# A change to a kernel

A Trainium2 kernel in Tile for eight cores. Each change is traced through the code before it is run; then its result is given, and at the end why.

## The inputs

From the reference program:

~~~python
kernel_name = 'mk_adj_resnorm_d4_adj_64_a9a1d7'
~~~

The reference program's inputs, by name, type and shape, before any split over the cores:

~~~text
x: bfloat16 [8, 2048, 64]
adj: bfloat16 [2048, 2048]
L0_gnn_embedding: bfloat16 [2048, 16]
L0_gnn_weight: bfloat16 [16, 3, 64, 64]
L0_gnn_bias: bfloat16 [16, 64]
L1_gnn_net_params: bfloat16 [8192]
L2_gnn_weight_self: bfloat16 [64, 64]
L2_gnn_weight_neighbor: bfloat16 [64, 64]
L2_gnn_bias: bfloat16 [64]
L3_gnn_weight: bfloat16 [320, 64]
L3_gnn_bias: bfloat16 [64]
~~~

## The kernel

This version passes the check below.

~~~python
import concourse.bass as bass
import concourse.tile as tile
from concourse import mybir
BF = mybir.dt.bfloat16
F32 = mybir.dt.float32
ALU = mybir.AluOpType
ACT = mybir.ActivationFunctionType
BL = (4, 4, 4, 2, 1, 1)
ET = mybir.EngineType
EPS = 1e-5
def input_shard_spec():
    return {"x": (("core_a", "core_b", "hbm"), None, None)}
def kernel(tc, ins, outs):
    nc = tc.nc
    x, adj = ins["x"], ins["adj"]
    emb, w0, b0 = ins["L0_gnn_embedding"], ins["L0_gnn_weight"], ins["L0_gnn_bias"]
    w1 = ins["L1_gnn_net_params"]
    w2s, w2n, b2 = ins["L2_gnn_weight_self"], ins["L2_gnn_weight_neighbor"], ins["L2_gnn_bias"]
    w3, b3 = ins["L3_gnn_weight"], ins["L3_gnn_bias"]
    out = outs[0]
    def bc(ap, axis, n):
        shape = list(ap.shape)
        shape.insert(axis, n)
        return ap.unsqueeze(axis).to_broadcast(shape)
    with tc.tile_pool(name="const", bufs=1) as cp, \
         tc.tile_pool(name="data", bufs=1) as dp, \
         tc.tile_pool(name="work", bufs=3) as wp, \
         tc.tile_pool(name="small", bufs=4) as sp, \
         tc.tile_pool(name="psum", bufs=1, space=bass.MemoryType.PSUM) as pp:
        def mm(o, lhsT, rhs, start):
            nc.tensor.matmul(o, lhsT, rhs, start=start, stop=True, skip_group_check=True)
        def v64(ps):
            return ps.rearrange("p (t f) -> p t f", f=64)
        def big(name):
            return pp.tile([128, 512], F32, tag="big", bufs=5, name=name)
        def wk(name, dt=F32, n=512):
            return pp.tile([128, n], dt, tag="wk", bufs=3, name=name)
        xc = cp.tile([128, 16, 2, 64], BF, name="xc")
        ec = cp.tile([128, 16, 128], BF, name="ec")
        nc.sync.dma_start(ec[:, :, 0:16], emb.rearrange("(t p) d -> p t d", p=128))
        nc.sync.dma_start(xc[:, :, 0, :], x[0].rearrange("(t p) f -> p t f", p=128))
        W = cp.tile([128, 8, 3, 64], BF, name="W")
        Rx = cp.tile([128, 64], BF, name="Rx")
        Re = cp.tile([128, 64], BF, name="Re")
        bt = cp.tile([16, 64], BF, name="bt")
        AT = cp.tile([128, 16, 2048], BF, name="AT")
        xT2 = cp.tile([128, 2048], BF, name="xT2")
        eT = cp.tile([128, 2048], BF, name="eT")
        w0v = w0.rearrange("(j h) k i o -> h k i j o", h=2)
        def loadW(k):
            for h in range(2):
                nc.sync.dma_start(W[h * 64:(h + 1) * 64, :, k, :], w0v[h][k])
        def loadA(k):
            r = slice(b0s[k] * 128, (b0s[k] + BL[k]) * 128)
            nc.sync.dma_start_transpose(AT[:, :, r], adj[r, :])
        b0s = [sum(BL[:k]) for k in range(len(BL))]
        warm = cp.tile([128, 128], BF, name="warm")
        nc.vector.memset(warm[:], 0.0)
        nc.vector.memset(ec[:, 0:8, 16:128], 0.0)
        nc.gpsimd.memset(ec[:, 8:16, 16:128], 0.0)
        loadW(0)
        loadW(2)
        nc.sync.dma_start(bt[:], b0[:, :])
        loadA(0)
        loadW(1)
        for k in range(1, len(BL)):
            loadA(k)
        BD = cp.tile([128, 7, 128], BF, name="BD")
        raw = cp.tile([128, 7, 64], BF, name="raw")
        w1v = w1.rearrange("(l f g) -> f l g", l=2, f=64)
        w3v = w3.rearrange("(k i) o -> i k o", k=5)
        braw = cp.tile([128, 2, 64], BF, name="braw")
        ident = cp.tile([128, 128], BF, name="ident")
        nc.vector.memset(ident[:], 0.0)
        Sel = cp.tile([128, 8, 2, 64], BF, name="Sel")
        nc.vector.memset(Sel[:], 0.0)
        eps = cp.tile([128, 1], F32, name="eps")
        nc.vector.memset(eps[:], EPS)
        wsq = cp.tile([128, 1], F32, name="wsq")
        nc.scalar.activation(wsq[:], eps[:], ACT.Sqrt)
        nc.gpsimd.affine_select(out=ident[:], in_=ident[:], compare_op=ALU.not_equal, fill=1.0,
                                base=0, pattern=[[-1, 128]], channel_multiplier=1)
        nc.gpsimd.affine_select(out=Sel[:], in_=Sel[:], compare_op=ALU.not_equal, fill=1.0, base=0,
                                pattern=[[-2, 8], [-1, 2], [0, 64]], channel_multiplier=1)
        nc.vector.memset(BD[:], 0.0)
        for h in range(2):
            s = slice(h * 64, (h + 1) * 64)
            nc.sync.dma_start(BD[s, 0:2, s], w1v)
            nc.sync.dma_start(raw[s, 0, :], w2n[:, :])
            nc.sync.dma_start(raw[s, 1, :], w2s[:, :])
            nc.sync.dma_start(raw[s, 2:7, :], w3v)
        nc.sync.dma_start(braw[0:1, 0, :], b2[None, :])
        nc.sync.dma_start(braw[0:1, 1, :], b3[None, :])
        def centre(eng, dst, src, S, axis, n):
            eng.scalar_tensor_tensor(dst, bc(S, axis, 64), -1.0 / 64, src, ALU.mult, ALU.add)
        Wx = cp.tile([128, 8, 64], BF, name="Wx")
        Wm = cp.tile([128, 8, 64], BF, name="Wm")
        Wa = cp.tile([128, 8, 64], BF, name="Wa")
        Wd = wp.tile([128, 8, 64], F32, tag="Wd", bufs=1, name="Wd")
        Sw = cp.tile([128, 3, 8], F32, name="Sw")
        Sb = cp.tile([128, 1], F32, name="Sb")
        AX = mybir.AxisListType.X
        def prepR():
            nc.vector.memset(Rx[:], 0.0)
            nc.vector.memset(Re[:], 0.0)
            nc.vector.tensor_scalar(Rx[0:64, :], ident[0:64, 0:64], -1.0 / 64, None, ALU.add)
            nc.vector.tensor_reduce(Sb[0:16, :], bt[:], AX, ALU.add)
            nc.vector.scalar_tensor_tensor(Re[0:16, :], Sb[0:16, :].to_broadcast([16, 64]), -1.0 / 64,
                                           bt[:], ALU.mult, ALU.add)
        def prepWx():
            nc.vector.tensor_tensor(Wd[:], W[:, :, 0, :], W[:, :, 2, :], ALU.subtract)
            nc.vector.tensor_reduce(Sw[:, 0, :], Wd[:], AX, ALU.add)
            centre(nc.vector, Wx[:], Wd[:], Sw[:, 0, :], 2, 8)
        def prepW(k, dst):
            nc.vector.tensor_reduce(Sw[:, k, :], W[:, :, k, :], AX, ALU.add)
            centre(nc.vector, dst[:], W[:, :, k, :], Sw[:, k, :], 2, 8)
        pre = cp.tile([128, 5, 64], F32, name="pre")
        Sp = cp.tile([128, 5], F32, name="Sp")
        Sr = cp.tile([128, 2], F32, name="Sr")
        brow = cp.tile([128, 2, 4, 64], BF, name="brow")
        ones = cp.tile([128, 128], BF, name="ones")
        def prepRest():
            eng = nc.gpsimd
            for h in range(2):
                s = slice(h * 64, (h + 1) * 64)
                eng.tensor_copy(pre[s, 0, :], raw[s, 0, :])
                eng.tensor_tensor(pre[s, 1, :], raw[s, 1, :], ident[s, s], ALU.add)
                eng.tensor_tensor(pre[s, 3, :], raw[s, 3, :], raw[s, 5, :], ALU.add)
                eng.tensor_tensor(pre[s, 4, :], raw[s, 4, :], raw[s, 6, :], ALU.add)
                eng.tensor_tensor(pre[s, 2, :], raw[s, 2, :], pre[s, 4, :], ALU.subtract)
                eng.tensor_tensor(pre[s, 2, :], pre[s, 2, :], ident[s, s], ALU.add)
                eng.tensor_tensor(pre[s, 4, :], pre[s, 4, :], pre[s, 4, :], ALU.add)
            eng.memset(brow[:], 0.0)
            eng.memset(ones[:], 0.0)
            eng.memset(ones[0:1, :], 1.0)
            nc.vector.tensor_reduce(Sp[:], pre[:], AX, ALU.add)
            nc.vector.tensor_reduce(Sr[0:1, :], braw[0:1], AX, ALU.add)
            for h in range(2):
                s = slice(h * 64, (h + 1) * 64)
                centre(nc.vector, BD[s, 2:7, s], pre[s], Sp[s], 2, 5)
            for k in range(2):
                nc.vector.scalar_tensor_tensor(brow[0:1, k], bc(Sr[0:1, k:k + 1].to_broadcast([1, 64]), 1, 4),
                                               -1.0 / 64, bc(braw[0:1, k], 1, 4), ALU.mult, ALU.add)
        E = cp.tile([128, 8, 2048], BF, name="E")
        Ax = dp.tile([128, 16, 2, 64], BF, name="Ax")
        x1 = dp.tile([128, 16, 64], BF, name="x1")
        x2 = dp.tile([128, 16, 64], BF, name="x2")
        x3 = dp.tile([128, 16, 128], BF, name="x3")
        z = dp.tile([128, 16, 64], BF, name="z")
        u = [dp.tile([128, 16, 64], BF, name="u%d" % i) for i in range(4)]
        r3 = z
        xo = dp.tile([128, 4, 256], BF, name="xo")
        xT_2 = dp.tile([128, 16, 128], BF, name="xT_2")
        xT_3 = dp.tile([128, 2048], BF, name="xT_3")
        nc.gpsimd.memset(x3[:, :, 64:128], 0.0)
        ev = E[:, 0:4, :].rearrange("p a b -> p (a b)").rearrange("p (r q) -> p r q", r=8)
        def flat(ap):
            return ap.rearrange("p a b -> p (a b)")
        def ln_stats(ps):
            ss = sp.tile([128, 4], F32, tag="ss", name="ss")
            rs = sp.tile([128, 4], F32, tag="rs", name="rs")
            for t in range(4):
                jk = sp.tile([128, 64], BF, tag="jk", name="jk")
                nc.scalar.activation(jk[:], ps[:, t, :], ACT.Square, scale=0.125,
                                     accum_out=ss[:, t:t + 1])
            return ss, rs
        def ln_apply(ps, dst, st):
            ss, rs = st
            nc.scalar.activation(ss[:], ss[:], ACT.Sqrt, bias=eps[:])
            nc.vector.reciprocal(rs[:], ss[:])
            nc.vector.tensor_tensor(dst, ps, bc(rs[:], 2, 64), ALU.mult)
        def ln_full(y, dst):
            st = sp.tile([128, 4, 6], F32, tag="st", name="st")
            ag = sp.tile([128, 4, 2], F32, tag="ag", name="ag")
            rs = sp.tile([128, 4], F32, tag="rs", name="rs")
            for t in range(4):
                nc.vector.bn_stats(st[:, t, :], y[:, t, :])
            for t in range(4):
                nc.vector.bn_aggr(ag[:, t, :], st[:, t, :])
            nc.scalar.activation(rs[:], ag[:, :, 1], ACT.Sqrt, bias=eps[:])
            nc.vector.reciprocal(rs[:], rs[:])
            nm = sp.tile([128, 4], F32, tag="nm", name="nm")
            nc.vector.scalar_tensor_tensor(nm[:], ag[:, :, 0], -1.0, rs[:], ALU.mult, ALU.mult)
            for t in (0, 1):
                nc.scalar.activation(dst[:, t, :], y[:, t, :], ACT.Identity,
                                     scale=rs[:, t:t + 1], bias=nm[:, t:t + 1])
            nc.gpsimd.tensor_scalar(dst[:, 2, :], y[:, 2, :], ag[:, 2, 0:1], rs[:, 2:3],
                                    ALU.subtract, ALU.mult)
            nc.vector.tensor_scalar(dst[:, 3, :], y[:, 3, :], ag[:, 3, 0:1], rs[:, 3:4],
                                    ALU.subtract, ALU.mult)
        def trblock(src, b, dstT):
            dv = wp.tile([128, 2, 128], BF, tag="xTb", name="xTb") if dstT is None else dstT[:, 2 * b:2 * b + 2, :]
            pt = wk("pt", BF, 256)
            for pr in range(2):
                t = b * 4 + pr * 2
                nc.tensor.transpose(pt[:, pr * 128:(pr + 1) * 128], flat(src[:, t:t + 2, :]), ident[:])
            nc.scalar.copy(dv[:, :, :], pt[:].rearrange("p (a q) -> p a q", q=128))
            return dv
        def projblock(dv, w, udst, b):
            pu = wk("pu")
            for pr in range(2):
                mm(pu[:, pr * 128:(pr + 1) * 128], dv[:, pr, :], BD[:, w, :], pr == 0)
            nc.scalar.copy(udst[:, b * 4:(b + 1) * 4, :], v64(pu[:, 0:256]))
        def dupT(src, n, name):
            pt = wk("pd")
            for t in range(n):
                mm(pt[:, t * 128:(t + 1) * 128], flat(src(t)), ident[:], t == 0)
            o = wp.tile([128, 512], BF, tag="dT", bufs=4, name=name)
            nc.scalar.copy(o[:, 0:n * 128], pt[:, 0:n * 128])
            return o[:, 0:n * 128]
        def newY():
            return wp.tile([128, 8, 512], BF, tag="Y", bufs=4, name="Y")
        def ymul(Y, src, T0, n, cuts=((0, 2, 1), (2, 8, 0))):
            s = slice(T0 * 128, (T0 + n) * 128)
            q = slice((T0 % 4) * 128, (T0 % 4 + n) * 128)
            for (lo, hi, pool) in cuts:
                eng = nc.gpsimd if pool else nc.vector
                eng.tensor_tensor(Y[:, lo:hi, q], E[:, lo:hi, s], bc(src, 1, hi - lo), ALU.mult)
        out0 = []
        def o0g(g):
            return out0[g % 2][:, (g // 2) * 256:(g // 2 + 1) * 256]
        def o0(T):
            return o0g(T // 4)[:, (T % 4) * 64:(T % 4 + 1) * 64]
        def ymm(Y, T0, n, wt):
            for T in range(T0, T0 + n):
                for j in range(8):
                    mm(o0(T), Y[:, j, (T % 4) * 128:(T % 4 + 1) * 128], wt[:, j, :], False)
        def xmm(Y, T):
            st = T in (0, 4)
            if st:
                out0.append(big("out0"))
            mm(o0(T), xT2[:, T * 128:(T + 1) * 128], Rx[:], st)
            mm(o0(T), eT[:, T * 128:(T + 1) * 128], Re[:], False)
            ymm(Y, T, 1, Wx)
        def tr4(src, g, dst):
            pa = wk("pa", BF, 512)
            for t in range(4):
                nc.tensor.transpose(pa[:, t * 128:(t + 1) * 128], src(g * 4 + t), ident[:])
            nc.vector.tensor_copy(dst[:, g * 512:(g + 1) * 512], pa[:])
        def etr(g):
            tr4(lambda t: ec[:, t, :], g, eT)
        def xtr(g):
            tr4(lambda t: flat(xc[:, t]), g, xT2)
        def egroup(g, fill):
            gs = slice(g * 512, (g + 1) * 512)
            xs = xT2[:, gs]
            Y = newY()
            for j in range(8):
                pb = big("pe") if j % 4 == 3 else wk("pe")
                mm(pb[:], flat(Sel[:, j]), eT[:, gs], True)
                if j == 0:
                    if g < 2:
                        etr(2 + g)
                    xtr(g)
                if j == 5 or (j == 2 and g % 2):
                    nc.vector.tensor_copy(E[:, j, gs], pb[:])
                else:
                    nc.scalar.copy(E[:, j, gs], pb[:])
                if j == 1:
                    ymul(Y, xs, g * 4, 4, ((0, 1, 1), (1, 2, 1)))
                if j in (3, 5, 7):
                    lo, hi = {3: (2, 4), 5: (4, 6), 7: (6, 8)}[j]
                    ymul(Y, xs, g * 4, 4, ((lo, hi, 0),))
                if j % 2 == 1 and fill:
                    fill.pop(0)()
            return Y
        def hop1(k):
            ph = wk("hop1")
            n = BL[k]
            for t in range(n):
                T = b0s[k] + t
                for m in range(16):
                    mm(ph[:, t * 64:(t + 1) * 64], AT[:, m, T * 128:(T + 1) * 128], xc[:, m, 0, :],
                       t == 0 and m == 0)
            nc.scalar.copy(Ax[:, b0s[k]:b0s[k] + n], bc(v64(ph[:, 0:n * 64]), 2, 2))
        def dup1(k, Y, cuts=((0, 2, 1), (2, 8, 0))):
            d = dupT(lambda t: Ax[:, b0s[k] + t], BL[k], "AxT")
            ymul(Y, d, b0s[k], BL[k], cuts)
        hop2 = []
        def h2(T, ms):
            hb = T // 8
            st = len(hop2) <= hb
            if st:
                hop2.append(big("hop2"))
            for m in ms:
                mm(hop2[hb][:, (T % 8) * 64:(T % 8 + 1) * 64], AT[:, m, T * 128:(T + 1) * 128],
                   Ax[:, m, 0, :], st)
                st = False
        def hop2old(k):
            for T in range(b0s[k], b0s[k] + BL[k] if k else 0):
                h2(T, range(b0s[k]))
        def hop2new(k):
            for T in range(b0s[k] + BL[k]):
                h2(T, range(b0s[k], b0s[k] + BL[k]))
        def AAxT(g):
            AAx = wp.tile([128, 4, 2, 64], BF, tag="AAx", bufs=4, name="AAx")
            hv = v64(hop2[g // 2][:, (g % 2) * 256:(g % 2 + 1) * 256])
            nc.scalar.activation(AAx[:], bc(hv, 2, 2), ACT.Copy, scale=2.0)
            return AAx
        man = tc.manual_schedule(engines={ET.PE, ET.DVE, ET.Activation, ET.Pool})
        man.__enter__()
        pw = wk("warm")
        for i in range(30):
            mm(pw[:, 0:128], warm[:], warm[:], i == 0)
        etr(0)
        etr(1)
        nc.vector.tensor_copy(xc[:, :, 1, :], xc[:, :, 0, :])
        Yx = [egroup(0, [])]
        prepR()
        prepWx()
        def fills(g):
            return [lambda T=T: xmm(Yx[g], T) for T in range(g * 4, g * 4 + 4)]
        Yx.append(egroup(1, fills(0)))
        Yx.append(egroup(2, fills(1)))
        Yx.append(egroup(3, fills(2)))
        Y1 = []
        def block(k, mid, np=None):
            hop1(k)
            hop2old(k)
            for fn in mid:
                fn()
            if k < 4:
                Y1.append(newY())
            if k < 3:
                dup1(k, Y1[k])
            else:
                dup1(k, Y1[3], ((0, 8, 0),))
            hop2new(k)
        f3 = fills(3)
        block(0, f3[0:2])
        f3[2]()
        f3[3]()
        prepW(1, Wm)
        ymm(Y1[0], 0, 4, Wm)
        block(1, [])
        prepW(2, Wa)
        ymm(Y1[1], 4, 4, Wm)
        block(2, [])
        ymm(Y1[2], 8, 2, Wm)
        block(3, [])
        ymm(Y1[2], 10, 2, Wm)
        block(4, [])
        ymm(Y1[3], 12, 2, Wm)
        block(5, [])
        ORDER = [(0, 0), (0, 1), (0, 2), (0, 3), (1, 0), (1, 1), (1, 2), (2, 0), (3, 0),
                 (1, 3), (2, 1), (3, 1), (2, 2), (3, 2), (2, 3), (3, 3)]
        events = {}
        clock = [0]
        def at(i, fn):
            events.setdefault(i, []).append(fn)
        def run_events():
            for fn in events.pop(clock[0], []):
                fn()
        def hop(src, pre, post, perm=False):
            acc = [None] * 4
            cnt = [0] * 4
            def half(nb):
                return acc[nb][:, 0:256]
            for (mb, nb) in ORDER:
                run_events()
                st = False
                if acc[nb] is None:
                    acc[nb] = big("acc")
                    st = True
                if mb == 0 and pre is not None:
                    pre(nb, half(nb), st)
                    st = False
                for nt in range(4):
                    T = nb * 4 + nt
                    if perm:
                        cols = bass.ds(nb * 512 + nt, 128, step=4)
                    else:
                        cols = slice(T * 128, (T + 1) * 128)
                    for mt in range(4):
                        m = mb * 4 + mt
                        mm(half(nb)[:, nt * 64:(nt + 1) * 64], AT[:, m, cols], src[:, m, :], st)
                        st = False
                cnt[nb] += 1
                if cnt[nb] == 4:
                    post(nb, half(nb))
                clock[0] += 1
        def later(i, src, b, dstT, w, udst, gap=1):
            box = []
            at(i, lambda: box.append(trblock(src, b, dstT)))
            at(i + gap, lambda: projblock(box[0], w, udst, b))
        Y2, dT2 = [], []
        def d2(aa):
            dT2.append(dupT(lambda t: aa[:, t], 4, "AAT"))
        def y2(g, cuts=((0, 2, 1), (2, 8, 0))):
            Y2.append(newY())
            ymul(Y2[g], dT2[g], g * 4, 4, cuts)
        def lnx(g, st):
            ln_apply(v64(o0g(g)), x1[:, g * 4:(g + 1) * 4, :], st)
        def stats(g):
            return ln_stats(v64(o0g(g)))
        one = ((0, 1, 1), (1, 8, 0))
        a0 = AAxT(0)
        d2(a0)
        a1 = AAxT(1)
        a2 = AAxT(2)
        d2(a1)
        a3 = AAxT(3)
        ymm(Y1[3], 14, 2, Wm)
        d2(a2)
        d2(a3)
        y2(0)
        y2(1)
        y2(2, one)
        ymm(Y2[0], 0, 4, Wa)
        st0 = stats(0)
        lnx(0, st0)
        y2(3, one)
        ymm(Y2[1], 4, 4, Wa)
        st1 = stats(1)
        lnx(1, st1)
        b0v = trblock(x1, 0, None)
        ymm(Y2[2], 8, 4, Wa)
        projblock(b0v, 0, u[0], 0)
        st2 = stats(2)
        lnx(2, st2)
        b1v = trblock(x1, 1, None)
        def blk3():
            ymm(Y2[3], 12, 4, Wa)
            lnx(3, stats(3))
        at(0, lambda: projblock(b1v, 0, u[0], 1))
        at(1, blk3)
        later(3, x1, 2, None, 0, u[0])
        later(6, x1, 3, None, 0, u[0])
        prepRest()
        def post1a(nb, ps):
            nc.scalar.activation(z[:, nb * 4:(nb + 1) * 4, :], v64(ps), ACT.Relu)
            later(clock[0] + 3, z, nb, None, 1, u[1])
        hop(u[0], None, post1a)
        def post1b(nb, ps):
            y = wp.tile([128, 4, 64], F32, tag="y", name="y")
            nc.vector.scalar_tensor_tensor(y[:], v64(ps), 0.0, x1[:, nb * 4:(nb + 1) * 4, :],
                                           ALU.max, ALU.add)
            ln_full(y, x2[:, nb * 4:(nb + 1) * 4, :])
            later(clock[0] + 6, x2, nb, xT_2, 2, u[2])
        hop(u[1], None, post1b)
        def pre2(nb, ps, st):
            mm(ps, ones[:], flat(brow[:, 0]), st)
        def post2(nb, ps):
            for pr in range(2):
                mm(ps[:, pr * 128:(pr + 1) * 128], xT_2[:, 2 * nb + pr, :], BD[:, 3, :], False)
            st = ln_stats(v64(ps))
            ln_apply(v64(ps), x3[:, nb * 4:(nb + 1) * 4, 0:64], st)
            def tr3():
                pt = wk("pt", BF, 512)
                for t in range(4):
                    nc.tensor.transpose(pt[:, t * 128:(t + 1) * 128], x3[:, nb * 4 + t, :], ident[:])
                nc.vector.tensor_copy(xT_3[:, nb * 512:(nb + 1) * 512], pt[:])
            def pj3():
                pu = wk("pu")
                for t in range(4):
                    mm(pu[:, t * 64:(t + 1) * 64], xT_3[:, nb * 512 + t * 128:nb * 512 + (t + 1) * 128],
                       BD[:, 6, 0:64], t == 0)
                nc.scalar.copy(u[3][:, nb * 4:(nb + 1) * 4, :], v64(pu[:, 0:256]))
            at(clock[0] + 5, tr3)
            at(clock[0] + 6, pj3)
        hop(u[2], pre2, post2)
        def post3a(nb, ps):
            for t in range(4):
                mm(ps[:, t * 64:(t + 1) * 64], xT_3[:, nb * 512 + t * 128:nb * 512 + (t + 1) * 128],
                   BD[:, 5, 0:64], False)
            nc.scalar.copy(r3[:, nb * 4:(nb + 1) * 4, :], v64(ps))
        hop(u[3], None, post3a)
        def pre3(nb, ps, st):
            mm(ps, ones[:], flat(brow[:, 1]), st)
            for t in range(4):
                mm(ps[:, t * 64:(t + 1) * 64], xT_3[:, bass.ds(nb * 512 + t, 128, step=4)], BD[:, 4, 0:64], False)
        def post3b(nb, ps):
            st = ln_stats(v64(ps))
            ln_apply(v64(ps), v64(xo[:, nb, :]), st)
        hop(r3, pre3, post3b, perm=True)
        man.__exit__(None, None, None)
        with tc.collective(replica_groups=[list(range(8))], shared_outs=[ev], sems=4) as cc:
            for b in range(4):
                s = slice(b * 256, (b + 1) * 256)
                cc.remote_dma_broadcast_einops(ev[:, :, s], xo[:, b, :],
                                               remote_sem=cc.sems[b], repeat="R p f -> S p R f")
            for b in range(4):
                s = slice(b * 256, (b + 1) * 256)
                cc.wait_inc(cc.sems[b], 16, acquire=[ev[:, :, s]])
                o = out[:, b * 512:(b + 1) * 512, :].rearrange("r (p j) f -> p r (j f)", j=4)
                nc.sync.dma_start(o, ev[:, :, s])
~~~

## The check

Each version is built for the chip and then run in the instruction-level simulator with its race detector on. The run must end, and the outputs must be finite and agree with the reference within bounds. A version can fail by a data race, a semaphore race, a deadlock, NaN or inf, wrong values, a read of memory that it has not written, or a refusal by the build. The simulator fills memory that was never written with NaN and refuses most reads of bytes that still belong to an earlier tile. Tile gives a tile its slot at its first write; tiles of one tag take their slots in the order in which the code first writes them, while other ready work may be reordered; a deadlock over slots is found when the kernel is built. The race detector takes semaphore waits and drains, with what follows from them, as order. Queue order serves between TensorE's matmuls and transposes, except in the row-tile case below; on another engine it does not order a compute instruction's write after an earlier compute instruction's read, whatever the distance. It also counts as data races, when nothing orders them, two engines on one PSUM bank and 32-partition quadrant, reads included; two matmuls from different row tiles of one tiling mode into one bank and quadrant; and two Pool instructions in which different Q7 cores both read or both write the same 16 partitions, the cores being counted from each operand's start partition. A wait on an engine's compute instruction covers its earlier compute instructions. Most reads of SBUF or PSUM bytes last written under another tensor's name are refused, padding included.

## Change 1, to the kernel above

~~~diff
--- before.py
+++ after.py
@@ -56,6 +56,8 @@
         b0s = [sum(BL[:k]) for k in range(len(BL))]
         warm = cp.tile([128, 128], BF, name="warm")
         nc.vector.memset(warm[:], 0.0)
+        nc.vector.memset(Rx[:], 0.0)
+        nc.vector.memset(Re[:], 0.0)
         nc.vector.memset(ec[:, 0:8, 16:128], 0.0)
         nc.gpsimd.memset(ec[:, 8:16, 16:128], 0.0)
         loadW(0)
@@ -101,8 +103,6 @@
         Sb = cp.tile([128, 1], F32, name="Sb")
         AX = mybir.AxisListType.X
         def prepR():
-            nc.vector.memset(Rx[:], 0.0)
-            nc.vector.memset(Re[:], 0.0)
             nc.vector.tensor_scalar(Rx[0:64, :], ident[0:64, 0:64], -1.0 / 64, None, ALU.add)
             nc.vector.tensor_reduce(Sb[0:16, :], bt[:], AX, ALU.add)
             nc.vector.scalar_tensor_tensor(Re[0:16, :], Sb[0:16, :].to_broadcast([16, 64]), -1.0 / 64,
@@ -150,8 +150,8 @@
         u = [dp.tile([128, 16, 64], BF, name="u%d" % i) for i in range(4)]
         r3 = z
         xo = dp.tile([128, 4, 256], BF, name="xo")
-        xT_2 = dp.tile([128, 16, 128], BF, name="xT_2")
-        xT_3 = dp.tile([128, 2048], BF, name="xT_3")
+        xT_2 = E[:, 4, :].rearrange("p (a b) -> p a b", b=128)
+        xT_3 = E[:, 5, :]
         nc.gpsimd.memset(x3[:, :, 64:128], 0.0)
         ev = E[:, 0:4, :].rearrange("p a b -> p (a b)").rearrange("p (r q) -> p r q", r=8)
         def flat(ap):
@@ -209,7 +209,7 @@
             nc.scalar.copy(o[:, 0:n * 128], pt[:, 0:n * 128])
             return o[:, 0:n * 128]
         def newY():
-            return wp.tile([128, 8, 512], BF, tag="Y", bufs=4, name="Y")
+            return wp.tile([128, 8, 512], BF, tag="Y", bufs=5, name="Y")
         def ymul(Y, src, T0, n, cuts=((0, 2, 1), (2, 8, 0))):
             s = slice(T0 * 128, (T0 + n) * 128)
             q = slice((T0 % 4) * 128, (T0 % 4 + n) * 128)
@@ -241,38 +241,37 @@
             tr4(lambda t: ec[:, t, :], g, eT)
         def xtr(g):
             tr4(lambda t: flat(xc[:, t]), g, xT2)
-        def egroup(g, fill):
+        def egroup(g, fill, dv):
             gs = slice(g * 512, (g + 1) * 512)
             xs = xT2[:, gs]
             Y = newY()
             for j in range(8):
                 pb = big("pe") if j % 4 == 3 else wk("pe")
                 mm(pb[:], flat(Sel[:, j]), eT[:, gs], True)
-                if j == 0:
-                    if g < 2:
-                        etr(2 + g)
-                    xtr(g)
-                if j == 5 or (j == 2 and g % 2):
+                if j in dv:
                     nc.vector.tensor_copy(E[:, j, gs], pb[:])
                 else:
                     nc.scalar.copy(E[:, j, gs], pb[:])
+                for fn in fill.get(j, []):
+                    fn()
                 if j == 1:
                     ymul(Y, xs, g * 4, 4, ((0, 1, 1), (1, 2, 1)))
                 if j in (3, 5, 7):
-                    lo, hi = {3: (2, 4), 5: (4, 6), 7: (6, 8)}[j]
-                    ymul(Y, xs, g * 4, 4, ((lo, hi, 0),))
-                if j % 2 == 1 and fill:
-                    fill.pop(0)()
+                    ymul(Y, xs, g * 4, 4, ((j - 1, j + 1, 0),))
             return Y
+        def hop1t(k, t, ph):
+            T = b0s[k] + t
+            for m in range(16):
+                mm(ph[:, t * 64:(t + 1) * 64], AT[:, m, T * 128:(T + 1) * 128], xc[:, m, 0, :],
+                   t == 0 and m == 0)
+        def hop1e(k, ph):
+            n = BL[k]
+            nc.scalar.copy(Ax[:, b0s[k]:b0s[k] + n], bc(v64(ph[:, 0:n * 64]), 2, 2))
         def hop1(k):
             ph = wk("hop1")
-            n = BL[k]
-            for t in range(n):
-                T = b0s[k] + t
-                for m in range(16):
-                    mm(ph[:, t * 64:(t + 1) * 64], AT[:, m, T * 128:(T + 1) * 128], xc[:, m, 0, :],
-                       t == 0 and m == 0)
-            nc.scalar.copy(Ax[:, b0s[k]:b0s[k] + n], bc(v64(ph[:, 0:n * 64]), 2, 2))
+            for t in range(BL[k]):
+                hop1t(k, t, ph)
+            hop1e(k, ph)
         def dup1(k, Y, cuts=((0, 2, 1), (2, 8, 0))):
             d = dupT(lambda t: Ax[:, b0s[k] + t], BL[k], "AxT")
             ymul(Y, d, b0s[k], BL[k], cuts)
@@ -292,10 +291,13 @@
         def hop2new(k):
             for T in range(b0s[k] + BL[k]):
                 h2(T, range(b0s[k], b0s[k] + BL[k]))
-        def AAxT(g):
+        def AAxT(g, dve=False):
             AAx = wp.tile([128, 4, 2, 64], BF, tag="AAx", bufs=4, name="AAx")
-            hv = v64(hop2[g // 2][:, (g % 2) * 256:(g % 2 + 1) * 256])
-            nc.scalar.activation(AAx[:], bc(hv, 2, 2), ACT.Copy, scale=2.0)
+            hv = bc(v64(hop2[g // 2][:, (g % 2) * 256:(g % 2 + 1) * 256]), 2, 2)
+            if dve:
+                nc.vector.tensor_scalar(AAx[:], hv, 2.0, None, ALU.mult)
+            else:
+                nc.scalar.activation(AAx[:], hv, ACT.Copy, scale=2.0)
             return AAx
         man = tc.manual_schedule(engines={ET.PE, ET.DVE, ET.Activation, ET.Pool})
         man.__enter__()
@@ -305,43 +307,48 @@
         etr(0)
         etr(1)
         nc.vector.tensor_copy(xc[:, :, 1, :], xc[:, :, 0, :])
-        Yx = [egroup(0, [])]
-        prepR()
-        prepWx()
-        def fills(g):
-            return [lambda T=T: xmm(Yx[g], T) for T in range(g * 4, g * 4 + 4)]
-        Yx.append(egroup(1, fills(0)))
-        Yx.append(egroup(2, fills(1)))
-        Yx.append(egroup(3, fills(2)))
-        Y1 = []
-        def block(k, mid, np=None):
+        def xm(T):
+            return lambda: xmm(Yx[T // 4], T)
+        Yx, Y1 = [], []
+        def prep0():
+            prepWx()
+            prepR()
+        Yx.append(egroup(0, {0: [lambda: etr(2), lambda: xtr(0), lambda: xtr(1)], 1: [prep0]}, ()))
+        Yx.append(egroup(1, {0: [lambda: etr(3)], 3: [lambda: xtr(2)], 5: [xm(0)], 7: [xm(1)]}, (2, 5)))
+        h0 = []
+        def h1first():
+            h0.append(big("hop1"))
+            hop1t(0, 0, h0[0])
+        Yx.append(egroup(2, {1: [lambda: xtr(3), xm(2)], 3: [xm(3)], 5: [h1first],
+                             7: [lambda: hop1t(0, 1, h0[0])]}, (2, 5)))
+        Yx.append(egroup(3, {1: [lambda: hop1t(0, 2, h0[0])],
+                             3: [lambda: hop1t(0, 3, h0[0]), lambda: hop1e(0, h0[0])],
+                             5: [xm(4)], 7: [xm(5)]}, (2, 5)))
+        def newY1(k):
+            if k < 4:
+                Y1.append(newY())
+            dup1(k, Y1[min(k, 3)], ((0, 2, 1), (2, 8, 0)) if k < 3 else ((0, 8, 0),))
+        newY1(0)
+        xm(6)()
+        xm(7)()
+        prepW(1, Wm)
+        hop2new(0)
+        xm(8)()
+        hop1(1)
+        hop2old(1)
+        for T in (9, 10, 11):
+            xm(T)()
+        newY1(1)
+        hop2new(1)
+        prepW(2, Wa)
+        ymm(Y1[0], 0, 4, Wm)
+        for T in range(12, 16):
+            xm(T)()
+        for k in range(2, 6):
             hop1(k)
             hop2old(k)
-            for fn in mid:
-                fn()
-            if k < 4:
-                Y1.append(newY())
-            if k < 3:
-                dup1(k, Y1[k])
-            else:
-                dup1(k, Y1[3], ((0, 8, 0),))
+            newY1(k)
             hop2new(k)
-        f3 = fills(3)
-        block(0, f3[0:2])
-        f3[2]()
-        f3[3]()
-        prepW(1, Wm)
-        ymm(Y1[0], 0, 4, Wm)
-        block(1, [])
-        prepW(2, Wa)
-        ymm(Y1[1], 4, 4, Wm)
-        block(2, [])
-        ymm(Y1[2], 8, 2, Wm)
-        block(3, [])
-        ymm(Y1[2], 10, 2, Wm)
-        block(4, [])
-        ymm(Y1[3], 12, 2, Wm)
-        block(5, [])
         ORDER = [(0, 0), (0, 1), (0, 2), (0, 3), (1, 0), (1, 1), (1, 2), (2, 0), (3, 0),
                  (1, 3), (2, 1), (3, 1), (2, 2), (3, 2), (2, 3), (3, 3)]
         events = {}
@@ -351,12 +358,12 @@
         def run_events():
             for fn in events.pop(clock[0], []):
                 fn()
-        def hop(src, pre, post, perm=False):
+        def hop(src, pre, post, perm=False, order=None):
             acc = [None] * 4
             cnt = [0] * 4
             def half(nb):
                 return acc[nb][:, 0:256]
-            for (mb, nb) in ORDER:
+            for (mb, nb) in (order or ORDER):
                 run_events()
                 st = False
                 if acc[nb] is None:
@@ -395,42 +402,50 @@
             return ln_stats(v64(o0g(g)))
         one = ((0, 1, 1), (1, 8, 0))
         a0 = AAxT(0)
+        a1 = AAxT(1, True)
+        ymm(Y1[1], 4, 2, Wm)
         d2(a0)
-        a1 = AAxT(1)
+        ymm(Y1[1], 6, 2, Wm)
+        d2(a1)
         a2 = AAxT(2)
-        d2(a1)
+        y2(0)
+        ymm(Y1[2], 8, 2, Wm)
+        d2(a2)
         a3 = AAxT(3)
-        ymm(Y1[3], 14, 2, Wm)
-        d2(a2)
+        y2(1)
+        ymm(Y1[2], 10, 2, Wm)
         d2(a3)
-        y2(0)
-        y2(1)
-        y2(2, one)
+        ymm(Y1[3], 12, 4, Wm)
         ymm(Y2[0], 0, 4, Wa)
         st0 = stats(0)
+        y2(2, ((0, 1, 1), (1, 4, 0)))
         lnx(0, st0)
-        y2(3, one)
+        ymul(Y2[2], dT2[2], 8, 4, ((4, 8, 0),))
         ymm(Y2[1], 4, 4, Wa)
+        b0v = trblock(x1, 0, None)
         st1 = stats(1)
+        y2(3, ((0, 1, 1), (1, 4, 0)))
+        projblock(b0v, 0, u[0], 0)
         lnx(1, st1)
-        b0v = trblock(x1, 0, None)
+        ymul(Y2[3], dT2[3], 12, 4, ((4, 8, 0),))
         ymm(Y2[2], 8, 4, Wa)
-        projblock(b0v, 0, u[0], 0)
+        b1v = trblock(x1, 1, None)
         st2 = stats(2)
+        projblock(b1v, 0, u[0], 1)
         lnx(2, st2)
-        b1v = trblock(x1, 1, None)
         def blk3():
             ymm(Y2[3], 12, 4, Wa)
             lnx(3, stats(3))
-        at(0, lambda: projblock(b1v, 0, u[0], 1))
-        at(1, blk3)
-        later(3, x1, 2, None, 0, u[0])
-        later(6, x1, 3, None, 0, u[0])
+        at(3, blk3)
+        later(5, x1, 2, None, 0, u[0])
+        later(8, x1, 3, None, 0, u[0], 2)
         prepRest()
         def post1a(nb, ps):
             nc.scalar.activation(z[:, nb * 4:(nb + 1) * 4, :], v64(ps), ACT.Relu)
             later(clock[0] + 3, z, nb, None, 1, u[1])
-        hop(u[0], None, post1a)
+        FIRST = [(m, n) for m in (0, 1) for n in range(4)] + [
+            (2, 0), (2, 1), (3, 0), (2, 2), (3, 1), (2, 3), (3, 2), (3, 3)]
+        hop(u[0], None, post1a, order=FIRST)
         def post1b(nb, ps):
             y = wp.tile([128, 4, 64], F32, tag="y", name="y")
             nc.vector.scalar_tensor_tensor(y[:], v64(ps), 0.0, x1[:, nb * 4:(nb + 1) * 4, :],
~~~

### Trace

1. Hunks in order.
- Rx and Re memsets move from `prepR` to setup.
- `xT_2` and `xT_3` become views of `E[:, 4, :]` and `E[:, 5, :]`.
- Tag "Y" goes from 4 to 5 slots.
- `egroup` takes a dict `fill` and a tuple `dv`; fills now run after the PSUM copy.
- `hop1` splits into `hop1t` and `hop1e`; block 0 uses a "big" PSUM bank.
- `AAxT` gets a VectorE form.
- The main sequence is reordered (xm, newY1, hop2old, hop2new).
- `hop` gets `order`; the first hop uses FIRST.
- The tail is reordered: y2(2) and y2(3) are split, blk3 moves to clock 3, and the x1 blocks move to clocks 5 and 8.

2. Space. One Y tile is 8*512*2 = 8192 bytes per partition. Removed: `xT_2`, 16*128*2 = 4096, and `xT_3`, 2048*2 = 4096. Net growth is 0. PSUM stays at 5+3 = 8 banks.

3. Rx and Re. Are all 128 rows defined at the first read? `nc.vector.memset(Rx[:], 0.0)` covers everything, then `prepR` rewrites rows 0-63 of Rx and 0-15 of Re. Both are traced after the memset on the same tiles, so Tile orders the overwrite. `prep0` runs in egroup 0 at j=1; the first reader is xm(0) in egroup 1 at j=5. Closed by that order.

4. Do transposes precede their readers? etr(0) and etr(1) run up front.
- Egroup 0, j=0 runs etr(2), xtr(0), xtr(1); its first ymul is at j=1 and reads xT2 group 0.
- Egroup 1 reads eT group 1 and xT2 group 1, both written; it runs etr(3) at j=0 and xtr(2) at j=3.
- Egroup 2 reads eT group 2 and xT2 group 2, and runs xtr(3) at j=1.
- Egroup 3 reads group 3 of both.

`ymul` at j=3 reads E rows 2 and 3, at j=7 rows 6 and 7; each copy into E stands above it. `Yx[T // 4]` is looked up at call time: xm(0) runs inside egroup 1, after egroup 0 was appended; xm(4) runs inside egroup 3, after Yx[1]. Nothing is read unwritten here.

5. Can "big" run out of slots? First writes go pe(0,3), pe(0,7), pe(1,3), out0[0] at (1,5), pe(1,7), pe(2,3), h0 at (2,5), pe(2,7), pe(3,3), out0[1] at (3,5), pe(3,7), hop2[0]. At pe(3,3) the live ones are out0[0], h0, possibly pe(2,7), and itself: 4 of 5. The `hop1e` at (3,3) runs after that copy and ends h0, before out0[1]. At hop2[1] four live: out0 twice, hop2 twice. A strict rotation would not suit out0[0], but slots come from a free pool, and the freed pe banks are available.

In the first hop, hop2 is gone after a3, and out0[0] (groups 0 and 2) after lnx(2). At clocks 0-2 acc[0..2] join out0[1]: 4. blk3 is run by `run_events()` at clock 3 before acc[3] is taken; even with out0[1] still draining there are 5. No cycle.

6. "wk" with 3 slots: each pe, pa, pd, pt, pu and ph tile has its copy traced before another long-lived one opens. In egroup the copy of pb now precedes the fills, so fewer are open than before.

7. "Y" with 5 slots. At Y1[0] the live ones are Yx1 (xm(6) and xm(7) follow), Yx2, Yx3: four with it. Y1[1] comes after xm(9)-xm(11), which end Yx2: Yx3, Y1[0], Y1[1]. Y1[2] follows `ymm(Y1[0], 0, 4, Wm)` and xm(15). At y2(0) the Y1[1] reads are done: Y1[2], Y1[3], Y2[0]; y2(1) makes four. Y2[2] and Y2[3] come after all Y1 reads. Tag "dT": dT2[0..3] use four slots, and every AxT was consumed earlier by its `ymul`. All fits in program order.

8. Is any term of out0 lost or duplicated? xm: 0-1 in egroup 1, 2-3 in egroup 2, 4-5 in egroup 3, then 6, 7, 8, 9-11, 12-15. Wm: 0-3, 4-5, 6-7, 8-9, 10-11, 12-15. Wa: 0-3, 4-7, 8-11, and blk3 with 12-15. `st = T in (0, 4)` clears each bank once, at its first matmul, since xm(0) and xm(4) precede every other write to their bank. The PSUM page of the Trainium skill says a matmul without first_mm overwrites where the bit is clear, so later columns begin correctly.

9. hop2 coverage. hop2new(0): T 0-3 with m 0-3. hop2old(1): T 4-7 with m 0-3; hop2new(1): T 0-7 with m 4-7. k=2: old T 8-11 with m 0-7, new T 0-11 with m 8-11. k=5: old T=15 with m 0-14, new T 0-15 with m 15. Every pair occurs once. `hop1e(0)` writes Ax[0:4] before newY1(0). For h0, `t == 0 and m == 0` gives one start in its own bank, although the four tiles are spread over two egroups.

10. Prepared weights: `prepW(1, Wm)` stands before the first Wm product, `prepW(2, Wa)` before the first Wa. newY1 for k=4,5 uses Y1[3] at columns 256 and 384. Closed.

11. The VectorE AAxT: `nc.vector.tensor_scalar(AAx[:], hv, 2.0, None, ALU.mult)` has one PSUM fp32 input with a zero-step dim and an SBUF bf16 output, which VectorE may do. a0 on ScalarE and a1 on VectorE read one bank, hop2[0], and the PSUM page counts read against read as a collision. Tile's bank tracker serializes a same-bank pair of engines within a tensor. The same holds for stats and lnx on out0 beside TensorE.

12. The views of E. Shapes: 2048 viewed as [16, 128], and a plain [128, 2048]. The last reads of E rows 4 and 5 are `ymul(Y2[3], dT2[3], 12, 4, ((4, 8, 0),))`, before the first hop. xT_2 is first written from post1b in the second hop, xT_3 in the third. Same tensor E, so Tile sees the write after read, and no other name owns the bytes. Could remote writes strike xT_3 while pre3 still reads it? `ev` is `E[:, 0:4, :]`, disjoint from rows 4 and 5. Each xT_2 slice is written by trblock before its projblock and post2. The step-4 slice of xT_3 stays inside 2048: 3*512 + 3 + 127*4 = 2047.

13. First hop timing. FIRST holds 16 distinct pairs; mb=2 is first used at clock 8, mb=3 at clock 10. x1 block 2: transpose at 5, projection at 6. Block 3: lnx(3) at 3, transpose at 8, projection at 10, run before iteration 10. Blocks 0 and 1 are projected before the hop. nb 0, 1, 2, 3 finish at 10, 12, 14, 15, so u[1] is projected at 14, 16, 18, 19. The next hop uses mb 0 at 16, mb 1 at 20, mb 2 at 23, mb 3 at 24. Every event comes ahead of its use and none is dropped.

14. Split y2: cuts 0-1, 1-4, then 4-8 cover rows 0-7 before `ymm(Y2[2], ...)` and blk3. trblock(x1, 0) follows lnx(0), trblock(x1, 1) follows lnx(1).

15. Weighing. No buffer runs short, each sum keeps its terms, and each new read has a writer traced before it. The riskiest new access is xT_2/xT_3 inside E; the line `ev = E[:, 0:4, :]` keeps remote writes off it, and the y2(3) reads come before it in tracked order. Second is the shared hop2 bank, closed by Tile's bank tracking. The forecast is a pass.

Verdict before the run: it passes the check (chance of passing: 86 in 100).

### Result

The version passed the check.

## Why change 1 passed

A near version read memory that it had not written, or went out of bounds:

~~~text
concourse.bass_interp.WorkerFailure: Worker process crashed during simulation: 1 (exit code 1), 2 (exit code 1), 3 (exit code 1), 4 (exit code 1), 5 (exit code 1), 6 (exit code 1), 7 (exit code 1), 8 (exit code 1)
Worker 1 raised RuntimeError: Attempt to read data for sbuf tensor u0_184 (id: 40) accessed memory that's uninitialized
(The other workers' errors are in this exception's `raised`, and on stderr.)
~~~

From that version to this one:

~~~diff
--- before.py
+++ after.py
@@ -359,10 +359,10 @@
             for fn in events.pop(clock[0], []):
                 fn()
-        def hop(src, pre, post, perm=False):
+        def hop(src, pre, post, perm=False, order=None):
             acc = [None] * 4
             cnt = [0] * 4
             def half(nb):
                 return acc[nb][:, 0:256]
-            for (mb, nb) in ORDER:
+            for (mb, nb) in (order or ORDER):
                 run_events()
                 st = False
@@ -439,10 +439,12 @@
         at(3, blk3)
         later(5, x1, 2, None, 0, u[0])
-        later(7, x1, 3, None, 0, u[0], 2)
+        later(8, x1, 3, None, 0, u[0], 2)
         prepRest()
         def post1a(nb, ps):
             nc.scalar.activation(z[:, nb * 4:(nb + 1) * 4, :], v64(ps), ACT.Relu)
             later(clock[0] + 3, z, nb, None, 1, u[1])
-        hop(u[0], None, post1a)
+        FIRST = [(m, n) for m in (0, 1) for n in range(4)] + [
+            (2, 0), (2, 1), (3, 0), (2, 2), (3, 1), (2, 3), (3, 2), (3, 3)]
+        hop(u[0], None, post1a, order=FIRST)
         def post1b(nb, ps):
             y = wp.tile([128, 4, 64], F32, tag="y", name="y")
~~~

The place most easily broken is the first hop, which reads `src[:, m, :]` from `u[0]` while blocks 2 and 3 are still being projected into it by clocked events. `later(8, x1, 3, None, 0, u[0], 2)` transposes at clock 8 and projects at clock 10. `run_events()` stands ahead of the matmuls of its clock, and `FIRST` puts `(3, 0)` at index 10, so block 3 is written just before its first read. Block 2 is projected at 6 and first read at 8.

The near version has `later(7, x1, 3, None, 0, u[0], 2)`, so its projection is at clock 9, and it walks `ORDER`, where `(3, 0)` is at index 8. The matmuls over m 12 to 15 are traced one clock before anything writes those bytes of `u[0]`. Its message names `u0_184` as uninitialized, which fits. The rule comes from the code (events run at their clock) and the message: Tile orders a read only after writes traced before it. In the original kernel, `later(6, x1, 3, None, 0, u[0])` projects at 7, before `ORDER` needs block 3 at 8.

On a chip. No chip run of this version is shown, and a pass in the simulator leaves that open.

The trace in hindsight. The forecast was right, and step 13 decided it: "transpose at 8, projection at 10, run before iteration 10", with mb=3 first used at 10. Recounted, that holds with no clock to spare. Its later figures also hold: nb finish at 10, 12, 14, 15, projections at 14, 16, 18, 19, uses at 16, 20, 23, 24. Step 15 put the E views first as the riskiest access, whereas the near run broke on `u[0]`. The result settles, for the simulator, the doubts on "big" slots in step 5, the shared hop2 bank in step 11 and the E views in step 12.

To carry over. Where producers are scheduled at clock indices against a loop order, list for each block the clock of its write and the index of its first read, again whenever either the delays or the order change.
